# A change to a kernel

A Trainium2 kernel in raw Bass. Each change is traced through the code before it is run; then its result is given, and at the end why.

## The inputs

From the reference program:

~~~python
kernel_name = 'mk_recurrent_d1_jaxref_r8_b1c799'
~~~

The reference program's inputs, by name, type and shape:

~~~text
L0_attn_x: float32 [8, 512, 128]
L0_attn_in_proj: float32 [128, 64]
L0_attn_out_proj: float32 [64, 128]
L0_attn_frequencies: float32 [64]
L0_attn_decays: float32 [64]
L0_attn_ss_W: float32 [128, 128]
L0_attn_ss_b: float32 [128]
L0_attn_gate_W: float32 [128, 128]
L0_attn_gate_b: float32 [128]
L0_attn_fin_W: float32 [128, 128]
L0_attn_fin_b: float32 [128]
L0_ffn_gate_w: float32 [8, 128]
L0_ffn_wg: float32 [8, 64, 128]
L0_ffn_wu: float32 [8, 64, 128]
L0_ffn_wd: float32 [8, 128, 64]
L0_ffn_sg: float32 [64, 128]
L0_ffn_su: float32 [64, 128]
L0_ffn_sd: float32 [128, 64]
~~~

## The kernel

This version passes the check below. Parts that the changes do not touch are left out, as marked.

~~~python
from contextlib import ExitStack
import numpy as np
import concourse.bass as bass
from concourse import mybir
F32 = mybir.dt.float32
F32R = mybir.dt.float32r
BF16 = mybir.dt.bfloat16
I32 = mybir.dt.int32
ALU = mybir.AluOpType
ACT = mybir.ActivationFunctionType
AX = mybir.AxisListType.X
P = 128
B, L, H = 8, 512, 128
C = L // P
NT = B * C
N = 64
E, F = 8, 64
EPS = 1e-5
PAIRS = E // 2
BLOCKS = PAIRS + 1
SHARED = PAIRS
GU = 2 * PAIRS + 1
RING = 2
CH = 16
def columns(*parts):
    at, out = 0, {}
    for name, width in parts:
        out[name] = (at, width)
        at += width
    return out, at
MODE_COLS, MODE_W = columns(("freq", 1), ("decay", 1), ("sign", 1), ("in", H), ("out", H))
EARLY_COLS, EARLY_W = columns(("ident", P), ("router", E))
WIDE_COLS, WIDE_W = columns(("gu", GU * P), ("gate", H), ("wd", BLOCKS * H))
LATE_COLS, LATE_W = columns(("ss", H), ("fin", H), ("ss_b", 1), ("gate_b", 1))
TWO_PI = 6.283185307179586
# ... lines 36 to 38 left out
ROUND = 1.5 * 2.0 ** 23
PI_BELOW = 3.1415925
BIG = 3.0e38
FWD = P + 1
REV = (C - 1) * P
TAB = FWD + REV
def layer(nc, x, modes, early, wide, late, fin_b, ident_bf, select, out):
    ctx = ExitStack()
    with ctx:
        def sb(name, shape, dt=F32):
            return ctx.enter_context(nc.sbuf_tensor(name, shape, dt))
        def sem(name):
            return ctx.enter_context(nc.semaphore(name))
        x_tok = sb("x_tok", [P, B, C, H])
        modes_sb = sb("modes_sb", [P, MODE_W])
        early_sb = sb("early_sb", [P, EARLY_W])
        state = sb("state", [P, C - 1, B, H])
        wide_sb = state[:, :, :, :].rearrange("p c b h -> p (c b h)")[:, 0:WIDE_W]
        late_sb = sb("late_sb", [P, LATE_W])
        fin_b_sb = sb("fin_b_sb", [P, H])
# ... lines 59 to 62 left out
        def part(t, cols, name):
            at, width = cols[name]
            return t[:, at:at + width]
        freq = part(modes_sb, MODE_COLS, "freq")
        decay = part(modes_sb, MODE_COLS, "decay")
# ... lines 68 to 75 left out
        def gu(t, block):
            return t[:, block * P:(block + 1) * P]
        gate_at = WIDE_COLS["gate"][0]
        stats = sb("stats", [P, NT, 6])
        moments = sb("moments", [P, NT, 2])
# ... lines 81 to 84 left out
        xn = sb("xn", [P, B, C, H])
# ... lines 86 to 91 left out
        top = sb("top", [P, NT])
        below = sb("below", [P, NT, E])
        expd = sb("expd", [P, NT, E])
        total = sb("total", [P, NT])
# ... lines 96 to 117 left out
        toeplitz = sb("toeplitz", [P, RING, CH, P])
        inside = sb("inside", [P, 2, 4, P])
        conv = xn
        act_g = sb("act_g", [P, 2, L])
# ... lines 122 to 130 left out
        k_dram = nc.dram_tensor("k_dram", (P, 2 * P), F32, kind="Internal").ap()
        conv_dram = nc.dram_tensor("conv_dram", (H, NT, P), F32, kind="Internal").ap()
        def bank(name):
            return ctx.enter_context(nc.psum_tensor(name, [P, L], F32))
# ... lines 135 to 152 left out
        logits_psum, below_ready, expd_ready = sem("logits_psum"), sem("below_ready"), sem("expd_ready")
        route, mode, parts_cleared = sem("route"), sem("mode"), sem("parts_cleared")
        parts_ready, weight_psum, weight_t_ready = sem("parts_ready"), sem("weight_psum"), sem("weight_t_ready")
        rate_ready, amp_ready, angle_ready, trig_ready = (
            sem("rate_ready"), sem("amp_ready"), sem("angle_ready"), sem("trig_ready"))
        decay_exp_ready = sem("decay_exp_ready")
        mix_ready, table_ready, taps_psum = sem("mix_ready"), sem("table_ready"), sem("taps_psum")
        kpad_ready, decay_t_ready, k_stored = sem("kpad_ready"), sem("decay_t_ready"), sem("k_stored")
        toeplitz_loaded = [sem(f"toeplitz_loaded{i}") for i in range(RING)]
        up_psum, act_g_ready, prod_ready = sem("up_psum"), sem("act_g_ready"), sem("prod_ready")
        bcast_psum, hidden_ready, down_psum = sem("bcast_psum"), sem("hidden_ready"), sem("down_psum")
        g_ready = sem("g_ready")
        hidden_hi_ready, hidden_lo_ready = sem("hidden_hi_ready"), sem("hidden_lo_ready")
        out_raw_ready, out_psum = sem("out_raw_ready"), sem("out_psum")
        inside_psum, inside_ready = sem("inside_psum"), sem("inside_ready")
        conv_loaded = [sem(f"conv_loaded{b}") for b in range(B)]
        inside_moved = [sem(f"inside_moved{i}") for i in range(2)]
        state_psum, state_ready = sem("state_psum"), sem("state_ready")
        gate_psum, gate_ready, inter_psum, conv_ready = (
            sem("gate_psum"), sem("gate_ready"), sem("inter_psum"), sem("conv_ready"))
        ss_psum, ssg_ready, both_ready = sem("ss_psum"), sem("ssg_ready"), sem("both_ready")
        fin_psum, s_g_ready, y_ready = sem("fin_psum"), sem("s_g_ready"), sem("y_ready")
        shift_ready, residual_ready = sem("shift_ready"), sem("residual_ready")
        logits_taken = sem("logits_taken")
        y_stored = [sem(f"y_stored{i}") for i in range(2)]
        STEPS = B * BLOCKS
        def routed_steps(s):
            return s // BLOCKS * PAIRS + min(s % BLOCKS, PAIRS)
        STATES = [(c, half) for c in range(1, C) for half in range(2)]
        JOBS = [
            ("turn", 0), ("route", 0), ("turn", 1), ("route", 1),
        ]
        AT_STEP = {
            1: ("weights", 0), 2: ("turn", 2), 3: ("route", 2), 4: ("weights", 1), 5: ("turn", 3),
            6: ("route", 3), 7: ("turn", 4), 8: ("route", 4), 9: ("weights", 2), 10: ("turn", 5),
            11: ("route", 5), 12: ("turn", 6), 13: ("route", 6), 14: ("turn", 7), 15: ("route", 7),
            16: ("out", 0), 17: ("out", 1), 18: ("weights", 3), 19: ("taps", 0), 20: ("state", 0),
            21: ("out", 2), 22: ("state", 1), 23: ("inside", 0), 24: ("out", 3), 25: ("inside", 1),
            26: ("state", 2), 27: ("inside", 2), 28: ("state", 3), 29: ("out", 4), 30: ("inside", 3),
            31: ("inside", 4), 32: ("state", 4), 33: ("inside", 5), 34: ("out", 5), 35: ("state", 5),
            36: ("inside", 6), 38: ("inside", 7), 39: ("out", 6), STEPS + 3: ("out", 7),
        }
        ALL_JOBS = JOBS + [AT_STEP[s] for s in sorted(AT_STEP)]
        GROUPS = [(0, 1), (1, 1), (2, 2), (4, 4)]
        NORM_AT = {0: ("statistics", 2), 1: ("normalise", 2), 3: ("statistics", 3), 4: ("normalise", 3),
                   5: ("statistics", 4), 6: ("normalise", 4), 8: ("statistics", 5), 9: ("normalise", 5),
                   10: ("statistics", 6), 11: ("normalise", 6), 12: ("statistics", 7), 13: ("normalise", 7)}
        EXP_AT = {6: 2, 15: 3}
        ROUTER_AT = {2: 1, 7: 2, 16: 3}
        MODES_AT = {13: 0, 14: 1, 17: 2, 18: 3}
        LAG = 3
        OUT_AT = {b * BLOCKS + SHARED + LAG + 1: b for b in range(B - 1)}
        def bank_free(eng, job):
            n = ALL_JOBS.index(job)
            if n == 0:
                return
            kind, i = ALL_JOBS[n - 1]
            if kind == "turn":
                eng.wait_ge(xt_hi_ready, i + 1)
            elif kind == "route":
                eng.wait_ge(logits_taken, i + 1)
            elif kind == "weights":
                eng.wait_ge(weight_t_ready, i + 1)
            elif kind == "out":
                eng.wait_ge(g_ready, i + 1)
            elif kind == "taps":
                eng.wait_ge(kpad_ready, 2)
                eng.wait_ge(decay_t_ready, 1)
            elif kind == "inside":
                eng.wait_ge(inside_ready, i + 1)
            else:
                eng.wait_ge(state_ready, i + 1)
        block = ctx.enter_context(nc.Block())
        @block.sync
        def _(sp):
            sp.dma_start(early_sb[:, :], early).then_inc(early_loaded, 16)
            for b in range(B):
                sp.dma_start(x_tok[:, b], x[b].rearrange("(c j) h -> j c h", j=P)).then_inc(x_loaded[b], 16)
                if b == 1:
                    sp.dma_start(wide_sb[:, 0:2 * P], wide[:, 0:2 * P]).then_inc(wide_loaded, 16)
                    sp.dma_start(modes_sb[:, :], modes).then_inc(modes_loaded, 16)
                    sp.dma_start(wide_sb[:, 2 * P:WIDE_W], wide[:, 2 * P:WIDE_W]).then_inc(wide_rest_loaded, 16)
                    sp.dma_start(ident16[:, :], ident_bf).then_inc(select_loaded, 16)
# ... lines 236 to 241 left out
            def load_toeplitz(k):
                if k >= RING:
                    sp.wait_ge(inside_psum, k - RING + 1)
                src = bass.AP(k_dram.tensor, k_dram.offset + k * CH * 2 * P, [[1, P], [2 * P, CH], [1, P]])
                sp.dma_start(toeplitz[:, k % RING], src).then_inc(toeplitz_loaded[k % RING], 16)
            for k in range(RING):
                load_toeplitz(k)
            for k in range(B):
                sp.wait_ge(inside_ready, k + 1)
                sp.dma_start(conv_dram[k * CH:(k + 1) * CH].rearrange("(r q) m i -> (q m) r i", q=4),
                             inside[:, k % 2, :, :]).then_inc(inside_moved[k % 2], 16)
                if k + RING < B:
                    load_toeplitz(k + RING)
# ... lines 255 to 265 left out
        def _(pool):
# ... lines 267 to 271 left out
            pool.wait_ge(consts_ready, 1)
            def root(b):
                pool.wait_ge(spread_ready, b + 1)
                at = slice(b * C, (b + 1) * C)
                pool.tensor_tensor(rstd[:, at], spread[:, at], minus_half[:, :], ALU.pow).then_inc(rstd_ready, 1)
            def low_part(b):
                pool.wait_ge(xt_full_ready, b + 1)
                pool.wait_ge(xt_hi_ready, b + 1)
                pool.tensor_tensor(xt_lo[:, b, :], xt_full[:, b % 2, :], xt_hi[:, b, :].bitcast(F32),
                                   ALU.subtract).then_inc(xt_lo_ready, 1)
            def wide_low_part(n, at, loaded):
                pool.wait_ge(wide_hi_ready, n + 1)
                pool.wait_ge(loaded, 16)
                pool.tensor_tensor(wide_lo[:, at], wide_sb[:, at], wide_hi[:, at].bitcast(F32),
                                   ALU.subtract).then_inc(wide_lo_ready, 1)
            def hidden_low_part(s):
                pool.wait_ge(hidden_hi_ready, s + 1)
                if s >= 3:
                    pool.wait_ge(down_psum, s - 2)
                pool.tensor_tensor(hidden_lo[:, s % 3, :], hidden[:, s % 3, :],
                                   hidden_hi[:, s % 3, :].bitcast(F32), ALU.subtract).then_inc(hidden_lo_ready, 1)
            def residual(b):
                pool.wait_ge(late_loaded, 32)
                pool.wait_ge(g_ready, b + 1)
                if b >= 1:
                    pool.wait_ge(residual_ready, b)
                pool.tensor_tensor(shift[:, :, :], g_all[:, b, :].rearrange("j (c h) -> j c h", c=C),
                                   fin_b_sb[:, :].unsqueeze(1).to_broadcast([P, C, H]), ALU.mult).then_inc(shift_ready, 1)
                pool.wait_ge(shift_ready, b + 1)
                pool.wait_ge(xn_ready, C * (b + 1))
                pool.tensor_tensor(x_tok[:, b], x_tok[:, b], shift[:, :, :], ALU.add).then_inc(residual_ready, 1)
            root(0)
            root(1)
            wide_low_part(0, slice(0, 2 * P), wide_loaded)
            low_part(0)
            low_part(1)
            wide_low_part(1, slice(2 * P, WIDE_W), wide_rest_loaded)
            pool.memset(kpad[:, :], 0.0).then_inc(kpad_ready, 1)
            for s in range(STEPS + LAG):
                if 2 <= s < STEPS + 2:
                    hidden_low_part(s - 2)
                kind, i = AT_STEP.get(s, ("", 0))
                if kind == "turn":
                    low_part(i)
                kind, i = NORM_AT.get(s, ("", 0))
                if kind == "statistics":
                    root(i)
                kind, i = AT_STEP.get(s - 1, ("", 0))
                if kind == "out":
                    residual(i)
            residual(B - 1)
        @block.scalar
        def _(act):
            act.preload_act_table(ACT.Exp)
            def high_part(n, at, loaded):
                act.wait_ge(loaded, 16)
                act.copy(wide_hi[:, at], wide_sb[:, at]).then_inc(wide_hi_ready, 1)
            def take_turned(b):
                act.wait_ge(xt_psum, b + 1)
                if b >= 2:
                    act.wait_ge(logits_psum, b - 1)
                    act.wait_ge(xt_lo_ready, b - 1)
                act.copy(xt_full[:, b % 2, :], ps_side[:, :]).then_inc(xt_full_ready, 1)
                act.copy(xt_hi[:, b, :], ps_side[:, :]).then_inc(xt_hi_ready, 1)
            def exponentials(group):
                b0, n = GROUPS[group]
                act.wait_ge(below_ready, group + 1)
                act.activation(expd[:, b0 * C:(b0 + n) * C, :], below[:, b0 * C:(b0 + n) * C, :],
                               ACT.Exp).then_inc(expd_ready, 1)
            high_part(0, slice(0, 2 * P), wide_loaded)
            take_turned(0)
            exponentials(0)
            take_turned(1)
            act.wait_ge(modes_loaded, 16)
            act.activation(rate[:, :], decay, ACT.Exp).then_inc(decay_exp_ready, 1)
            high_part(1, slice(2 * P, WIDE_W), wide_rest_loaded)
            exponentials(1)
            act.wait_ge(rate_ready, 1)
            act.wait_ge(steps_ready, 2)
            act.activation(amp[:, :], steps[:, :], ACT.Exp, scale=rate[:, 0:1]).then_inc(amp_ready, 1)
            def hidden_high_part(s):
                if s % BLOCKS < SHARED:
                    act.wait_ge(hidden_ready, routed_steps(s) + 1)
                else:
                    act.wait_ge(prod_ready, s + 1)
                if s >= 3:
                    act.wait_ge(down_psum, s - 2)
                act.copy(hidden_hi[:, s % 3, :], hidden[:, s % 3, :]).then_inc(hidden_hi_ready, 1)
            def take_down(b):
                act.wait_ge(down_psum, BLOCKS * (b + 1))
                if b >= 2:
                    act.wait_ge(out_psum, b - 1)
                act.copy(out_raw[:, b % 2, :], ps_o[b % 2][:, :]).then_inc(out_raw_ready, 1)
            def take_out(b):
                act.wait_ge(out_psum, b + 1)
                act.activation(g_all[:, b, :], ps_side[:, :], ACT.Silu).then_inc(g_ready, 1)
            def take_inside(k):
                act.wait_ge(inside_psum, k + 1)
                if k >= 2:
                    act.wait_ge(inside_moved[k % 2], 16 * (k // 2))
                act.copy(inside[:, k % 2, :, :],
                         ps_side[:, :].rearrange("p (r i) -> p r i", r=4)[:, :, ::-1]).then_inc(inside_ready, 1)
            def gate_silu(s):
                act.wait_ge(up_psum, s + 1)
                if s >= 2:
                    act.wait_ge(prod_ready, s - 1)
                if s % BLOCKS < SHARED:
                    act.activation(act_g[:, s % 2, :], ps_g[s % 2][:, :], ACT.Silu).then_inc(act_g_ready, 1)
                else:
                    act.activation(act_g[F:P, s % 2, :], ps_g[s % 2][0:F, :], ACT.Silu).then_inc(act_g_ready, 1)
            for s in range(STEPS + LAG + 1):
                if s < STEPS:
                    gate_silu(s)
                kind, i = AT_STEP.get(s, ("", 0))
                if kind == "turn":
                    take_turned(i)
                if kind == "inside":
                    take_inside(i)
                if kind == "out":
                    if i < B - 1:
                        take_out(i)
                if 2 <= s < STEPS + 2:
                    hidden_high_part(s - 2)
                if s in EXP_AT:
                    exponentials(EXP_AT[s])
                if MODES_AT.get(s) == 2:
                    act.wait_ge(angle_ready, 2)
                    act.wait_ge(consts_ready, 2)
                    act.activation(trig[0:N, :], phase[0:N, :], ACT.Sin, scale=-1.0,
                                   bias=half_pi[0:N, 0:1]).then_inc(trig_ready, 1)
                    act.activation(trig[N:P, :], phase[N:P, :], ACT.Sin).then_inc(trig_ready, 1)
                if s in OUT_AT:
                    take_down(OUT_AT[s])
            take_down(B - 1)
            take_out(B - 1)
            for b in range(B + 1):
                if b < B:
                    act.wait_ge(gate_psum, b + 1)
                    if b >= 2:
                        act.wait_ge(both_ready, b - 1)
                    act.activation(gated[:, b % 2, :], ps_gate[b % 2][:, :], ACT.Gelu,
                                   bias=gate_b).then_inc(gate_ready, 1)
                if b >= 1:
                    act.wait_ge(ss_psum, b)
                    if b >= 3:
                        act.wait_ge(both_ready, b - 2)
                    act.activation(ssg[:, (b - 1) % 2, :], ps_ss[(b - 1) % 2][:, :], ACT.Gelu,
                                   bias=ss_b).then_inc(ssg_ready, 1)
        @block.vector
        def _(dve):
            done = {}
            def link(ins, s):
                done[s.name] = done.get(s.name, 0) + 1
                ins.then_inc(s, 1)
                dve.wait_ge(s, done[s.name])
            def modes_part(n):
                if n == 0:
                    dve.wait_ge(modes_loaded, 16)
                    dve.wait_ge(steps_ready, 2)
                    link(dve.tensor_scalar(omega[:, :], freq, TWO_PI, None, ALU.mult), mode)
                    link(dve.tensor_scalar(phase[:, :], steps[:, :], omega[:, 0:1], None, ALU.mult), mode)
                    link(dve.tensor_scalar(turns[:, :], phase[:, :], 1.0 / TWO_PI, ROUND, ALU.mult, ALU.add), mode)
                    link(dve.tensor_scalar(turns[:, :], turns[:, :], ROUND, None, ALU.subtract), mode)
                elif n == 1:
                    for tp in (TP1, TP2, TP3):
                        link(dve.scalar_tensor_tensor(phase[:, :], turns[:, :], -tp, phase[:, :],
                                                      ALU.mult, ALU.add), mode)
                elif n == 2:
                    link(dve.tensor_scalar(phase[:, :], phase[:, :], PI_BELOW, -PI_BELOW, ALU.min, ALU.max), mode)
                    dve.scalar_tensor_tensor(turns[0:N, :], phase[0:N, :], -1.0, phase[0:N, :], ALU.mult,
                                             ALU.max).then_inc(angle_ready, 1)
                    dve.wait_ge(angle_ready, 1)
                    dve.tensor_copy(phase[0:N, :], turns[0:N, :]).then_inc(angle_ready, 1)
                else:
                    dve.tensor_tensor(mix[:, :], part(modes_sb, MODE_COLS, "in"), part(modes_sb, MODE_COLS, "out"),
                                      ALU.mult).then_inc(mix_ready, 1)
                    dve.wait_ge(mix_ready, 1)
                    dve.tensor_scalar(mix_signed[:, :], mix[:, :], sign, None, ALU.mult).then_inc(mix_ready, 1)
                    dve.wait_ge(trig_ready, 2)
                    dve.wait_ge(amp_ready, 1)
                    dve.tensor_tensor(table[:, :], amp[:, :], trig[:, :], ALU.mult).then_inc(table_ready, 1)
            def statistics(b):
                dve.wait_ge(x_loaded[b], 16)
                for c in range(C):
                    dve.bn_stats(stats[:, b * C + c, :], x_tok[:, b, c, :]).then_inc(stats_ready, 1)
                dve.wait_ge(stats_ready, C * (b + 1))
                for c in range(C):
                    dve.bn_aggr(moments[:, b * C + c, :], stats[:, b * C + c, :]).then_inc(moments_ready, 1)
                dve.wait_ge(moments_ready, C * (b + 1))
                dve.tensor_scalar(spread[:, b * C:(b + 1) * C], moments[:, b * C:(b + 1) * C, 1], EPS, None,
                                  ALU.add).then_inc(spread_ready, 1)
            def normalise(b):
                dve.wait_ge(rstd_ready, b + 1)
                for c in range(C):
                    t = b * C + c
                    dve.tensor_scalar(xn[:, b, c, :], x_tok[:, b, c, :], moments[:, t, 0:1], rstd[:, t:t + 1],
                                      ALU.subtract, ALU.mult).then_inc(xn_ready, 1)
            def take_logits(b):
                dve.wait_ge(logits_psum, b + 1)
                dve.tensor_copy(logits[:, b * C:(b + 1) * C, :].rearrange("p t e -> p (t e)"),
                                ps_side[:, 0:C * E]).then_inc(logits_taken, 1)
            def views(group):
                b0, n = GROUPS[group]
                tiles = slice(b0 * C, (b0 + n) * C)
                return (tiles, lambda t: t[:, tiles, :],
                        lambda t: t[:, tiles].unsqueeze(2).to_broadcast([P, n * C, E]))
            def router_below(group):
                tiles, v, each = views(group)
                dve.wait_ge(logits_taken, sum(GROUPS[group]))
                link(dve.tensor_reduce(top[:, tiles], v(logits), AX, ALU.max), route)
                dve.tensor_tensor(v(below), v(logits), each(top), ALU.subtract).then_inc(below_ready, 1)
            def router_pick(group):
                tiles, v, each = views(group)
                dve.wait_ge(below_ready, group + 1)
                link(dve.scalar_tensor_tensor(v(key), v(below), 0.0, v(rank), ALU.is_ge, ALU.mult), route)
                link(dve.tensor_reduce(best[:, tiles], v(key), AX, ALU.max), route)
                link(dve.tensor_tensor(v(first), v(key), each(best), ALU.is_equal), route)
                link(dve.scalar_tensor_tensor(v(rest), v(first), -BIG, v(below), ALU.mult, ALU.add), route)
                link(dve.tensor_reduce(top[:, tiles], v(rest), AX, ALU.max), route)
                link(dve.tensor_tensor(v(rest), v(rest), each(top), ALU.is_ge), route)
                link(dve.tensor_tensor(v(key), v(rest), v(rank), ALU.mult), route)
                link(dve.tensor_reduce(best[:, tiles], v(key), AX, ALU.max), route)
                link(dve.tensor_tensor(v(second), v(key), each(best), ALU.is_equal), route)
                link(dve.tensor_tensor(v(first), v(first), v(second), ALU.add), route)
            def router_weights(group):
                tiles, v, each = views(group)
                dve.wait_ge(expd_ready, group + 1)
                link(dve.tensor_reduce(total[:, tiles], v(expd), AX, ALU.add), route)
                link(dve.reciprocal(rtotal[:, tiles], total[:, tiles]), route)
                link(dve.tensor_tensor(v(weight), v(expd), v(first), ALU.mult), route)
                link(dve.tensor_tensor(v(weight), v(weight), each(rtotal), ALU.mult), route)
                link(dve.tensor_copy(parts[:, tiles, 0, :], v(weight)), route)
                link(dve.tensor_tensor(v(remain), v(weight), parts[:, tiles, 0, :], ALU.subtract), route)
                link(dve.tensor_copy(parts[:, tiles, 1, :], v(remain)), route)
                link(dve.tensor_tensor(v(remain), v(remain), parts[:, tiles, 1, :], ALU.subtract), route)
                dve.tensor_copy(parts[:, tiles, 2, :], v(remain)).then_inc(parts_ready, 1)
            dve.memset(parts[:, :, 3, :], 0.0).then_inc(parts_cleared, 1)
            dve.wait_ge(rank_ready, 1)
            link(dve.tensor_copy(rank[:, :, :], ranki[:, :, :]), route)
            statistics(0)
            statistics(1)
            normalise(0)
            normalise(1)
            take_logits(0)
            router_below(0)
            router_pick(0)
            take_logits(1)
            router_below(1)
            router_weights(0)
            dve.wait_ge(decay_exp_ready, 1)
            dve.tensor_scalar(rate[:, :], rate[:, :], -1.0, None, ALU.mult).then_inc(rate_ready, 1)
            for s in range(STEPS + 1):
                b, j = divmod(s, BLOCKS)
                def product(s):
                    dve.wait_ge(act_g_ready, s + 1)
                    dve.wait_ge(up_psum, s + 1)
                    if s >= 2:
                        dve.wait_ge(hidden_ready, routed_steps(s - 1))
                    dve.tensor_tensor(prod[:, s % 2, :], act_g[:, s % 2, :], ps_u[s % 2][:, :],
                                      ALU.mult).then_inc(prod_ready, 1)
                def job_result(s):
                    kind, i = AT_STEP.get(s, ("", 0))
                    if kind == "route":
                        take_logits(i)
                    if kind == "weights":
                        b0, n = GROUPS[i]
                        dve.wait_ge(weight_psum, i + 1)
                        dve.tensor_copy(weight_t[:, b0:b0 + n, :].rearrange("p b j -> p (b j)"),
                                        ps_side16[:, 0:n * P]).then_inc(weight_t_ready, 1)
                    if kind == "taps":
                        dve.wait_ge(taps_psum, 1)
                        dve.wait_ge(kpad_ready, 1)
                        dve.tensor_copy(kpad[:, 0:P], ps_side[:, 0:P]).then_inc(kpad_ready, 1)
                        dve.tensor_copy(decay_t[:, :, :].rearrange("p k m -> p (k m)"),
                                        ps_side[:, P:L]).then_inc(decay_t_ready, 1)
                    if kind == "state":
                        c, half = STATES[i]
                        dve.wait_ge(mix_ready, 2)
                        dve.wait_ge(state_psum, i + 1)
                        dve.tensor_tensor(state[:, c - 1, 4 * half:4 * half + 4, :],
                                          ps_side[:, :].rearrange("m (b h) -> m b h", h=H),
                                          mix_signed[:, :].unsqueeze(1).to_broadcast([P, 4, H]),
                                          ALU.mult).then_inc(state_ready, 1)
                def weigh(s):
                    dve.wait_ge(prod_ready, s + 1)
                    dve.wait_ge(bcast_psum, routed_steps(s) + 1)
                    if s >= 3:
                        dve.wait_ge(hidden_lo_ready, s - 2)
                    dve.tensor_tensor(hidden[:, s % 3, :], prod[:, s % 2, :], ps_w[:, :],
                                      ALU.mult).then_inc(hidden_ready, 1)
                def shared_product(s):
                    dve.wait_ge(act_g_ready, s + 1)
                    if s >= 3:
                        dve.wait_ge(hidden_lo_ready, s - 2)
                    dve.tensor_tensor(hidden[F:P, s % 3, :], act_g[F:P, s % 2, :], ps_g[s % 2][F:P, :],
                                      ALU.mult).then_inc(prod_ready, 1)
                if s < STEPS and j < SHARED:
                    product(s)
                if s < STEPS and j == SHARED:
                    shared_product(s)
                job_result(s)
                if s >= 1 and j != 0:
                    weigh(s - 1)
                kind, i = NORM_AT.get(s, ("", 0))
                if kind == "statistics":
                    statistics(i)
                if kind == "normalise":
                    normalise(i)
                if s in EXP_AT:
                    router_below(EXP_AT[s])
                if s in ROUTER_AT:
                    router_pick(ROUTER_AT[s])
                    router_weights(ROUTER_AT[s])
                if s in MODES_AT:
                    modes_part(MODES_AT[s])
            for b in range(B + 2):
                if b < B:
                    dve.wait_ge(inter_psum, b + 1)
                    dve.wait_ge(conv_loaded[b], 16)
                    later = conv[:, b, 1:C, :].rearrange("p c i -> p (c i)")
                    dve.tensor_tensor(later, later, ps_inter[b % 2][:, P:L], ALU.add).then_inc(conv_ready, 1)
                if 1 <= b <= B:
                    k = b - 1
                    dve.wait_ge(gate_ready, k + 1)
                    dve.wait_ge(ssg_ready, k + 1)
                    if k >= 2:
                        dve.wait_ge(fin_psum, k - 1)
                    dve.tensor_tensor(both[:, k % 2, :], gated[:, k % 2, :], ssg[:, k % 2, :],
                                      ALU.mult).then_inc(both_ready, 1)
                if b >= 2:
                    k = b - 2
                    dve.wait_ge(fin_psum, k + 1)
                    dve.tensor_tensor(s_g[:, k % 2, :], ps_fin[k % 2][:, :], g_all[:, k, :],
                                      ALU.mult).then_inc(s_g_ready, 1)
                    dve.wait_ge(s_g_ready, k + 1)
                    dve.wait_ge(residual_ready, k + 1)
                    if k >= 2:
                        dve.wait_ge(y_stored[k % 2], 16 * (k // 2))
                    dve.tensor_tensor(y_out[:, k % 2, :], s_g[:, k % 2, :],
                                      x_tok[:, k].rearrange("j c h -> j (c h)"), ALU.add).then_inc(y_ready, 1)
        @block.tensor
        def _(pe):
            def three(ps, hi, lo, b):
                pe.matmul(ps, hi, xt_hi[:, b, :], start=True, stop=False)
                pe.matmul(ps, lo, xt_hi[:, b, :], start=False, stop=False)
                return pe.matmul(ps, hi, xt_lo[:, b, :], start=False, stop=True)
            def turn_tokens(b):
                pe.wait_ge(xn_ready, C * (b + 1))
                for c in range(C):
                    mm = pe.transpose(ps_side[:, c * P:(c + 1) * P], xn[:, b, c, :], ident)
                mm.then_inc(xt_psum, 1)
            def route_tokens(b):
                pe.wait_ge(xt_full_ready, b + 1)
                for c in range(C):
                    mm = pe.matmul(ps_side[:, c * E:(c + 1) * E], xt_full[:, b % 2, c * P:(c + 1) * P], router,
                                   start=True, stop=True)
                mm.then_inc(logits_psum, 1)
            def turn_weights(group):
                b0, n = GROUPS[group]
                if group == 0:
                    pe.wait_ge(select_loaded, 32)
                    pe.wait_ge(parts_cleared, 1)
                pe.wait_ge(parts_ready, group + 1)
                for i in range(n):
                    b = b0 + i
                    mm = pe.transpose(ps_side16[:, i * P:(i + 1) * P],
                                      parts[:, b * C:(b + 1) * C, :, :].rearrange("p t k e -> p (t k e)"),
                                      ident16[:, :])
                mm.then_inc(weight_psum, 1)
            def up(s):
                b, j = divmod(s, BLOCKS)
                pe.wait_ge(wide_lo_ready, 1 if s == 0 else 2)
                pe.wait_ge(xt_lo_ready, b + 1)
                if s >= 2:
                    pe.wait_ge(prod_ready, s - 1)
                mm = three(ps_g[s % 2][:, :], gu(wide_hi, 2 * j), gu(wide_lo, 2 * j), b)
                if j < SHARED:
                    mm = three(ps_u[s % 2][:, :], gu(wide_hi, 2 * j + 1), gu(wide_lo, 2 * j + 1), b)
                mm.then_inc(up_psum, 1)
            def spread_weights(s):
                b, j = divmod(s, BLOCKS)
                for group, (b0, n) in enumerate(GROUPS):
                    if j == 0 and b == b0:
                        pe.wait_ge(weight_t_ready, group + 1)
                if s:
                    pe.wait_ge(hidden_ready, routed_steps(s))
                for c in range(C):
                    mm = pe.matmul(ps_w[:, c * P:(c + 1) * P], select_sb[:, j, c, :], weight_t[:, b, :],
                                   start=True, stop=True)
                mm.then_inc(bcast_psum, 1)
            def down(s):
                b, j = divmod(s, BLOCKS)
                pe.wait_ge(hidden_hi_ready, s + 1)
                if j == 0 and b >= 2:
                    pe.wait_ge(out_raw_ready, b - 1)
                lo = F if j == SHARED else 0
                at = slice(wd_at + j * H, wd_at + (j + 1) * H)
                ps = ps_o[b % 2][:, :]
                pe.matmul(ps, wide_hi[lo:P, at], hidden_hi[lo:P, s % 3, :], start=(j == 0), stop=False)
                pe.matmul(ps, wide_lo[lo:P, at], hidden_hi[lo:P, s % 3, :], start=False, stop=False)
                pe.wait_ge(hidden_lo_ready, s + 1)
                pe.matmul(ps, wide_hi[lo:P, at], hidden_lo[lo:P, s % 3, :], start=False,
                          stop=(j == SHARED)).then_inc(down_psum, 1)
            def turn_out(b):
                pe.wait_ge(out_raw_ready, b + 1)
                for c in range(C):
                    mm = pe.transpose(ps_side[:, c * P:(c + 1) * P], out_raw[:, b % 2, c * P:(c + 1) * P], ident)
                mm.then_inc(out_psum, 1)
            def taps():
                pe.wait_ge(table_ready, 1)
                pe.wait_ge(mix_ready, 1)
                pe.matmul(ps_side[:, 0:P], mix[0:N, :], table[0:N, TAB - P:TAB], start=True, stop=True)
                for k in range(C - 1):
                    at = FWD + (C - 2 - k) * P
                    mm = pe.transpose(ps_side[:, (k + 1) * P:(k + 2) * P], table[:, at:at + P], ident)
                mm.then_inc(taps_psum, 1)
            def inside_chunks(k):
                pe.wait_ge(toeplitz_loaded[k % RING], 16 * (k // RING + 1))
                for r in range(4):
                    for q in range(4):
                        u = xn[:, :, :, k * CH + 4 * r + q].rearrange("j b c -> j (b c)")
                        mm = pe.matmul(ps_side[32 * q:32 * q + 32, r * P:(r + 1) * P], u,
                                       toeplitz[:, k % RING, 4 * r + q, :], start=True, stop=True,
                                       skip_group_check=True)
                mm.then_inc(inside_psum, 1)
            def chunk_state(i):
                c, half = STATES[i]
                for before in range(c):
                    mm = pe.matmul(ps_side[:, :], decay_t[:, c - 1 - before, :],
                                   xn[:, 4 * half:4 * half + 4, before, :], start=(before == 0),
                                   stop=(before == c - 1))
                mm.then_inc(state_psum, 1)
            def do(job):
                bank_free(pe, job)
                kind, i = job
                if kind == "turn":
                    turn_tokens(i)
                if kind == "route":
                    route_tokens(i)
                if kind == "weights":
                    turn_weights(i)
                if kind == "taps":
                    taps()
                if kind == "out":
                    turn_out(i)
                if kind == "inside":
                    inside_chunks(i)
                if kind == "state":
                    chunk_state(i)
            pe.wait_ge(early_loaded, 16)
            for job in JOBS:
                do(job)
            for s in range(STEPS + LAG):
                if s < STEPS:
                    up(s)
                if s in AT_STEP:
                    do(AT_STEP[s])
                if 1 <= s <= STEPS and (s - 1) % BLOCKS < SHARED:
                    spread_weights(s - 1)
                if s >= LAG:
                    down(s - LAG)
            def gate(b):
                if b < 2:
                    pe.wait_ge(prod_ready, STEPS)
                else:
                    pe.wait_ge(gate_ready, b - 1)
                three(ps_gate[b % 2][:, :], wide_hi[:, gate_at:gate_at + H], wide_lo[:, gate_at:gate_at + H],
                      b).then_inc(gate_psum, 1)
            def inter(b):
                if b == 0:
                    pe.wait_ge(state_ready, len(STATES))
                if b >= 2:
                    pe.wait_ge(conv_ready, b - 1)
                for c in range(1, C):
                    mm = pe.matmul(ps_inter[b % 2][:, c * P:(c + 1) * P], state[:, c - 1, b, :],
                                   table[:, 1:1 + P], start=True, stop=True)
                mm.then_inc(inter_psum, 1)
            def ss(b):
                pe.wait_ge(conv_ready, b + 1)
                if b == 0:
                    pe.wait_ge(hidden_ready, routed_steps(STEPS))
                if b == 1:
                    pe.wait_ge(g_ready, B)
                if b >= 2:
                    pe.wait_ge(ssg_ready, b - 1)
                pe.matmul(ps_ss[b % 2][:, :], ss_w, conv[:, b, :, :].rearrange("p c i -> p (c i)"),
                          start=True, stop=True).then_inc(ss_psum, 1)
            def fin(b):
                pe.wait_ge(both_ready, b + 1)
                if b < 2:
                    pe.wait_ge(out_raw_ready, B)
                else:
                    pe.wait_ge(s_g_ready, b - 1)
                for c in range(C):
                    mm = pe.matmul(ps_fin[b % 2][:, c * P:(c + 1) * P], both[:, b % 2, c * P:(c + 1) * P], fin_w,
                                   start=True, stop=True)
                mm.then_inc(fin_psum, 1)
            for b in range(B + 2):
                if b < B:
                    gate(b)
                    inter(b)
                if b == 0:
                    do(("out", B - 1))
                if 1 <= b <= B:
                    ss(b - 1)
                if b >= 2:
                    fin(b - 2)
def kernel(**inputs):
    import concourse.bacc as bacc
    from concourse.bass_utils import run_bass_kernel_spmd as run
    a = {name: np.asarray(v) for name, v in inputs.items()}
    f32 = np.float32
    def col(v):
        return v.reshape(-1, 1)
    def twice(v):
        return np.concatenate([v, v], axis=0)
    sign = np.concatenate([np.ones((N, 1), f32), -np.ones((N, 1), f32)])
    modes = np.concatenate([
        col(twice(a["L0_attn_frequencies"])), col(twice(a["L0_attn_decays"])), sign,
        twice(a["L0_attn_in_proj"].T), twice(a["L0_attn_out_proj"])], axis=1)
    early = np.concatenate([np.eye(P, dtype=f32), a["L0_ffn_gate_w"].T], axis=1)
    wg, wu = a["L0_ffn_wg"], a["L0_ffn_wu"]
    gus = []
    for j in range(PAIRS):
        for w in (wg, wu):
            gus.append(w[2 * j:2 * j + 2].reshape(P, H).T)
# ... lines 798 to 809 left out
    arrays = {
        "x": a["L0_attn_x"], "modes": modes, "early": early, "wide": wide, "late": late,
        "fin_b": a["L0_attn_fin_b"], "ident_bf": np.eye(P, dtype=bf), "select": select.reshape(P, PAIRS, C, P),
    }
    arrays = {k: np.ascontiguousarray(v) for k, v in arrays.items()}
    nc = bacc.Bacc("TRN2", target_bir_lowering=False, num_devices=1)
    args = [nc.dram_tensor(k, v.shape, mybir.dt.from_np(v.dtype), kind="ExternalInput").ap()
            for k, v in arrays.items()]
    out = nc.dram_tensor("out", (B, L, H), F32, kind="ExternalOutput").ap()
    layer(nc, *args, out)
    r = run(nc, [arrays], core_ids=[0])
    return r.results[0]["out"]
~~~

## The check

Each version is built for the chip and then run in the instruction-level simulator with its race detector on. The run must end, and the outputs must be finite and agree with the reference within bounds. A version can fail by a data race, a semaphore race, a deadlock, NaN or inf, wrong values, a read of memory that it has not written, or a refusal by the build. The simulator fills memory that was never written with NaN and refuses most reads of bytes that still belong to an earlier tile.

## Change 1, to the kernel above

~~~diff
--- before.py
+++ after.py
@@ -178,28 +178,35 @@
         STEPS = B * BLOCKS
         def routed_steps(s):
             return s // BLOCKS * PAIRS + min(s % BLOCKS, PAIRS)
-        STATES = [(c, half) for c in range(1, C) for half in range(2)]
+        STATES = [(c, half) for half in range(2) for c in range(1, C)]
         JOBS = [
             ("turn", 0), ("route", 0), ("turn", 1), ("route", 1),
         ]
         AT_STEP = {
-            1: ("weights", 0), 2: ("turn", 2), 3: ("route", 2), 4: ("weights", 1), 5: ("turn", 3),
-            6: ("route", 3), 7: ("turn", 4), 8: ("route", 4), 9: ("weights", 2), 10: ("turn", 5),
-            11: ("route", 5), 12: ("turn", 6), 13: ("route", 6), 14: ("turn", 7), 15: ("route", 7),
-            16: ("out", 0), 17: ("out", 1), 18: ("weights", 3), 19: ("taps", 0), 20: ("state", 0),
-            21: ("out", 2), 22: ("state", 1), 23: ("inside", 0), 24: ("out", 3), 25: ("inside", 1),
-            26: ("state", 2), 27: ("inside", 2), 28: ("state", 3), 29: ("out", 4), 30: ("inside", 3),
-            31: ("inside", 4), 32: ("state", 4), 33: ("inside", 5), 34: ("out", 5), 35: ("state", 5),
-            36: ("inside", 6), 38: ("inside", 7), 39: ("out", 6), STEPS + 3: ("out", 7),
+            1: ("weights", 0), 3: ("turn", 2), 4: ("route", 2), 5: ("weights", 1), 6: ("turn", 3),
+            7: ("route", 3), 10: ("weights", 2), 11: ("out", 0), 12: ("taps", 0), 13: ("turn", 4),
+            14: ("route", 4), 15: ("state", 0), 16: ("turn", 5), 17: ("route", 5), 18: ("out", 1),
+            19: ("state", 1), 20: ("weights", 3), 21: ("turn", 6), 22: ("route", 6), 23: ("turn", 7),
+            24: ("route", 7), 25: ("out", 2), 26: ("state", 2), 27: ("inside", 0), 28: ("out", 3),
+            29: ("inside", 1), 30: ("weights", 4), 31: ("inside", 2), 32: ("state", 3), 33: ("inside", 3),
+            34: ("out", 4), 35: ("inside", 4), 36: ("state", 4), 37: ("inside", 5), 38: ("state", 5),
+            39: ("inside", 6), 40: ("inside", 7), 41: ("out", 5), 42: ("out", 6), STEPS + 3: ("out", 7),
         }
         ALL_JOBS = JOBS + [AT_STEP[s] for s in sorted(AT_STEP)]
-        GROUPS = [(0, 1), (1, 1), (2, 2), (4, 4)]
-        NORM_AT = {0: ("statistics", 2), 1: ("normalise", 2), 3: ("statistics", 3), 4: ("normalise", 3),
-                   5: ("statistics", 4), 6: ("normalise", 4), 8: ("statistics", 5), 9: ("normalise", 5),
-                   10: ("statistics", 6), 11: ("normalise", 6), 12: ("statistics", 7), 13: ("normalise", 7)}
-        EXP_AT = {6: 2, 15: 3}
-        ROUTER_AT = {2: 1, 7: 2, 16: 3}
-        MODES_AT = {13: 0, 14: 1, 17: 2, 18: 3}
+        GROUPS = [(0, 1), (1, 1), (2, 2), (4, 2), (6, 2)]
+        VECTOR_AT = {
+            0: [("statistics", 2)], 1: [("normalise", 2), ("weigh", 1)], 2: [("statistics", 3)],
+            4: [("normalise", 3), ("modes", 0)], 5: [("modes", 1)], 6: [("modes", 2)],
+            7: [("below", 2), ("pick", 2)], 8: [("pick_second", 2)], 9: [("weigh", 2), ("modes", 3)],
+            10: [("statistics", 4)], 11: [("normalise", 4)], 12: [("statistics", 5)], 13: [("normalise", 5)],
+            14: [("statistics", 6)], 16: [("normalise", 6)],
+            17: [("below", 3), ("pick", 3)], 18: [("pick_second", 3), ("weigh", 3)],
+            20: [("statistics", 7)], 21: [("normalise", 7)],
+            25: [("below", 4), ("pick", 4)], 26: [("pick_second", 4)], 28: [("weigh", 4)],
+        }
+        def steps_of(kind):
+            return {s: i for s, work in VECTOR_AT.items() for k, i in work if k == kind}
+        STATISTICS_AT, BELOW_AT, MODES_AT = steps_of("statistics"), steps_of("below"), steps_of("modes")
         LAG = 3
         OUT_AT = {b * BLOCKS + SHARED + LAG + 1: b for b in range(B - 1)}
         def bank_free(eng, job):
@@ -307,15 +314,14 @@
             low_part(1)
             wide_low_part(1, slice(2 * P, WIDE_W), wide_rest_loaded)
             pool.memset(kpad[:, :], 0.0).then_inc(kpad_ready, 1)
-            for s in range(STEPS + LAG):
+            for s in range(STEPS + LAG + 1):
+                if s in STATISTICS_AT:
+                    root(STATISTICS_AT[s])
                 if 2 <= s < STEPS + 2:
                     hidden_low_part(s - 2)
                 kind, i = AT_STEP.get(s, ("", 0))
                 if kind == "turn":
                     low_part(i)
-                kind, i = NORM_AT.get(s, ("", 0))
-                if kind == "statistics":
-                    root(i)
                 kind, i = AT_STEP.get(s - 1, ("", 0))
                 if kind == "out":
                     residual(i)
@@ -392,8 +398,8 @@
                         take_out(i)
                 if 2 <= s < STEPS + 2:
                     hidden_high_part(s - 2)
-                if s in EXP_AT:
-                    exponentials(EXP_AT[s])
+                if s in BELOW_AT:
+                    exponentials(BELOW_AT[s])
                 if MODES_AT.get(s) == 2:
                     act.wait_ge(angle_ready, 2)
                     act.wait_ge(consts_ready, 2)
@@ -486,6 +492,8 @@
                 link(dve.scalar_tensor_tensor(v(key), v(below), 0.0, v(rank), ALU.is_ge, ALU.mult), route)
                 link(dve.tensor_reduce(best[:, tiles], v(key), AX, ALU.max), route)
                 link(dve.tensor_tensor(v(first), v(key), each(best), ALU.is_equal), route)
+            def router_pick_second(group):
+                tiles, v, each = views(group)
                 link(dve.scalar_tensor_tensor(v(rest), v(first), -BIG, v(below), ALU.mult, ALU.add), route)
                 link(dve.tensor_reduce(top[:, tiles], v(rest), AX, ALU.max), route)
                 link(dve.tensor_tensor(v(rest), v(rest), each(top), ALU.is_ge), route)
@@ -515,8 +523,11 @@
             take_logits(0)
             router_below(0)
             router_pick(0)
+            router_pick_second(0)
             take_logits(1)
             router_below(1)
+            router_pick(1)
+            router_pick_second(1)
             router_weights(0)
             dve.wait_ge(decay_exp_ready, 1)
             dve.tensor_scalar(rate[:, :], rate[:, :], -1.0, None, ALU.mult).then_inc(rate_ready, 1)
@@ -572,18 +583,21 @@
                 job_result(s)
                 if s >= 1 and j != 0:
                     weigh(s - 1)
-                kind, i = NORM_AT.get(s, ("", 0))
-                if kind == "statistics":
-                    statistics(i)
-                if kind == "normalise":
-                    normalise(i)
-                if s in EXP_AT:
-                    router_below(EXP_AT[s])
-                if s in ROUTER_AT:
-                    router_pick(ROUTER_AT[s])
-                    router_weights(ROUTER_AT[s])
-                if s in MODES_AT:
-                    modes_part(MODES_AT[s])
+                for kind, i in VECTOR_AT.get(s, []):
+                    if kind == "statistics":
+                        statistics(i)
+                    if kind == "normalise":
+                        normalise(i)
+                    if kind == "below":
+                        router_below(i)
+                    if kind == "pick":
+                        router_pick(i)
+                    if kind == "pick_second":
+                        router_pick_second(i)
+                    if kind == "weigh":
+                        router_weights(i)
+                    if kind == "modes":
+                        modes_part(i)
             for b in range(B + 2):
                 if b < B:
                     dve.wait_ge(inter_psum, b + 1)
@@ -721,18 +735,9 @@
             pe.wait_ge(early_loaded, 16)
             for job in JOBS:
                 do(job)
-            for s in range(STEPS + LAG):
-                if s < STEPS:
-                    up(s)
-                if s in AT_STEP:
-                    do(AT_STEP[s])
-                if 1 <= s <= STEPS and (s - 1) % BLOCKS < SHARED:
-                    spread_weights(s - 1)
-                if s >= LAG:
-                    down(s - LAG)
             def gate(b):
                 if b < 2:
-                    pe.wait_ge(prod_ready, STEPS)
+                    pe.wait_ge(prod_ready, STEPS - 1 + b)
                 else:
                     pe.wait_ge(gate_ready, b - 1)
                 three(ps_gate[b % 2][:, :], wide_hi[:, gate_at:gate_at + H], wide_lo[:, gate_at:gate_at + H],
@@ -766,9 +771,25 @@
                     mm = pe.matmul(ps_fin[b % 2][:, c * P:(c + 1) * P], both[:, b % 2, c * P:(c + 1) * P], fin_w,
                                    start=True, stop=True)
                 mm.then_inc(fin_psum, 1)
+            for s in range(STEPS + LAG):
+                if s < STEPS:
+                    up(s)
+                if s == STEPS:
+                    gate(0)
+                if s == STEPS + 1:
+                    inter(0)
+                if s == STEPS + 2:
+                    gate(1)
+                if s in AT_STEP:
+                    do(AT_STEP[s])
+                if 1 <= s <= STEPS and (s - 1) % BLOCKS < SHARED:
+                    spread_weights(s - 1)
+                if s >= LAG:
+                    down(s - LAG)
             for b in range(B + 2):
-                if b < B:
+                if 2 <= b < B:
                     gate(b)
+                if 1 <= b < B:
                     inter(b)
                 if b == 0:
                     do(("out", B - 1))
~~~

### Trace

1. Hunks in order.
 - `STATES` becomes half-major.
 - `AT_STEP` gets new steps and a fifth `weights` job; it drives `ps_side`/`ps_side16` and `bank_free`.
 - `GROUPS` has five entries. `VECTOR_AT` replaces `NORM_AT`, `EXP_AT`, `ROUTER_AT` and the old `MODES_AT`.
 - Pool runs one more trip, and `root` moves to the head of the step.
 - ACT's `exponentials` follows `BELOW_AT`.
 - `router_pick` is split in two, and group 1's picks move ahead of the loop.
 - DVE dispatches the `VECTOR_AT` list.
 - PE: `gate(0)`, `inter(0)` and `gate(1)` move into the step loop at 40, 41 and 42, and gate's wait becomes `STEPS - 1 + b`.

2. Half-major states. State 0, 1, 2 are (1,0), (2,0), (3,0) at steps 15, 19, 26; state 3, 4, 5 are (1,1), (2,1), (3,1) at 32, 36, 38. `chunk_state` reads `xn[:, 4*half:4*half+4, before, :]`. Half 0 needs batches 0 to 3. PE's turn 3 at step 6 already waited `xn_ready` 16. Half 1 needs 4 to 7; turn 7 at step 23 waited 32. `inside` 0 at step 27 reads every batch, also after 23. The DVE writer uses the same `STATES[i]`, and `inter(0)` waits `state_ready` 6.

3. `state` overlays `wide_sb`. Could the write at step 15 hit bytes still being read? ACT's `high_part` and Pool's `wide_low_part` are the readers. `up(1)` waits `wide_lo_ready` 2, each of which followed `wide_hi_ready`, and DVE's write waits `state_psum`, issued by PE after that. Ordered.

4. `decay_t`, `mix` and `table` are needed earlier. `MODES_AT` is {4:0, 5:1, 6:2, 9:3}. DVE step 6 gives `angle_ready` 2; ACT step 6 runs the two Sin instructions; DVE step 9 waits `trig_ready` 2 and `amp_ready` 1 and gives `table_ready`. PE taps at 12 waits that and `mix_ready`. Does ACT's wait at step 6 form a cycle? DVE before modes 2 needs `act_g` 7, which ACT issues first in step 6, and `weigh(5)`, which needs `spread_weights(5)` on PE after turn 3. Turn 3 needs `xn_ready` 16 from DVE step 4. No arc returns to ACT's Sin. State 0 at 15 reads `decay_t`; `bank_free` for turn 4 at 13 already waited `decay_t_ready` 1.

5. Bank `ps_side` rotation. PE executes jobs in sorted step order, and ("out", 7) at key 43 lies outside `range(43)`, so it is done once, at final b = 0. Its predecessor is ("out", 6), giving `g_ready` 7. Each job's consumer step equals its PE step: route, weights, taps and state on DVE (last at 38, loop to 40); turn, out and inside on ACT (last at 42, loop to 43). The wait after taps covers both copies. Every bank reuse has a matching wait.

6. Out jobs. `OUT_AT` puts `take_down(b)` at 5b+8: 8, 13, 18, 23, 28, 33, 38. Outs stand at 11, 18, 25, 28, 34, 41, 42, each later. Reverse direction: `take_down(b)` waits `out_psum` b-1. For b = 2 at 18, out 0 was at 11; b = 3 at 23, out 1 at 18; b = 4 at 28, out 2 at 25; b = 5 at 33, out 3 at 28; b = 6 at 38, out 4 at 34; b = 7 after the loop, out 5 at 41. The tightest pair has three steps, so no cycle. PE `down(10)` at step 13 waits `out_raw_ready` 1 from ACT step 8.

7. Turns against `up`. Turns 2 to 7 are at 3, 6, 13, 16, 21, 23; `up` first needs those batches at 10, 15, 20, 25, 30, 35. Normalise is at 1, 4, 11, 13, 16, 21, always before the turn. The two-slot `xt_full` is guarded by `logits_psum` b-1 and `xt_lo_ready` b-1; turns and routes alternate, so both are earlier.

8. Router groups. Group 2: `sum((2,2))` = 4 logits, route 3 at 7, below at 7 after `job_result(7)`, pick_second 8, weigh 9, weights 10, first spread of s = 10 at PE step 11. Group 3: sum 6, route 5 at 17, weigh 18, weights 20, spread of 20 at 21. Group 4: sum 8, route 7 at 24, below 25, weigh 28, weights 30, spread of 30 at 31. Group 1 is picked before the loop, weighed at 1, turned at 5, spread at 6. Group 0 is also picked twice before its `router_weights(0)`. Does the split lose a dependency? `first` leaves `router_pick` through `link`, which waits on DVE, so `router_pick_second` reads it complete; slices are per group. The Trainium skill's VectorE page says the pipe drain does not make a same-engine read-after-write safe; `link` supplies the semaphore wait. `expd_ready` is counted in order: two before the loop, then 7, 17, 25.

9. Pool `root` now precedes `hidden_low_part(s-2)`. Does DVE need that Pool step before its statistics? At s, `weigh(s-1)` waits `hidden_lo_ready` s-3, produced at Pool step s-2; a `shared_product(s)` waits s-2, produced at Pool step s-1 (s = 14). PE's preceding `down(s-4)` needs s-3. All are earlier Pool steps. For s = 12, taps waits `g_ready` 1 from ACT step 11, which needs no Pool step 12. So the reordering cannot lock. `rstd_ready` counts stay 0 to 7 in sequence.

10. Pool residuals. `residual(0)` moves from step 17 to 12; it waits `late_loaded` 32. The late load's issue is in left-out lines. In the passing order, DVE `shared_product(19)` waits `hidden_lo_ready` 17, which Pool produces after `residual(0)`, and that precedes taps' DVE copy; so the late load did not depend on taps. Trip s = 43 picks up `AT_STEP[42]`, `residual(6)`, and batch 7 follows. Each batch occurs once; `x_tok[:, b]` is written only after `xn_ready` C*(b+1).

11. The relaxed gate wait. The declarations of `ps_gate` and `ps_inter` are left out. The printed waits (ss on `hidden_ready` and `g_ready`, fin on `out_raw_ready`) suggest that gate and inter take the pairs used by `ps_g` and `ps_u`. With parity kept, `gate(0)` meets slot 0, whose last trip is s = 38; `prod_ready` 39 means `product(38)` has read `ps_u[0]`, after `act_g_ready` 39, so ACT has left `ps_g[0]`. `inter(0)` is again slot 0. `gate(1)` waits 40, when `shared_product(39)` has left `ps_g[1]`; `inter(1)` comes later. Either assignment of the two pairs holds; only a parity-crossing alias would break it.

12. Late order on PE. s = 40: gate 0, inside 7, `down(37)`; 41: inter 0, out 5, `down(38)`; 42: gate 1, out 6, `down(39)`. `inter(0)` needs DVE step 38 only. The final loop starts gate at 2 and inter at 1, so counts run 1 to 8. `gate(2)` waits `gate_ready` 1, which ACT gives after `take_out(7)`; out 7 was issued at b = 0. No cycle. `late_sb` for ACT's bias is ordered by the chain late load, `residual(0)`, `hidden_lo_ready`, PE, `gate_psum`.

13. The conv load into `xn`: its waits are left out. State 5 (38) still precedes inside 7 (40) on PE, as it preceded before (35 and 38), so a wait on the final inside still covers all `xn` readers. Toeplitz loads need only `inside_psum` and earlier moves; back-to-back insides 6 and 7 merely stall.

14. Weighing: no fault found. The riskiest new access is `gate(0)` writing its bank at step 40, closed by `pe.wait_ge(prod_ready, STEPS - 1 + b)` under kept parity. The remaining doubt is a buffer alias in unseen lines. The forecast is a pass.

Verdict before the run: it passes the check (chance of passing: 85 in 100).

### Result

The version passed the check.

## Why change 1 passed

A near version read memory that it had not written, or went out of bounds:

~~~text
RuntimeError: Attempt to read data for sbuf tensor xn (id: 22) accessed memory that's partially uninitialized
~~~

From that version to this one:

~~~diff
--- before.py
+++ after.py
@@ -179,5 +179,5 @@
         def routed_steps(s):
             return s // BLOCKS * PAIRS + min(s % BLOCKS, PAIRS)
-        STATES = [(c, half) for c in range(1, C) for half in range(2)]
+        STATES = [(c, half) for half in range(2) for c in range(1, C)]
         JOBS = [
             ("turn", 0), ("route", 0), ("turn", 1), ("route", 1),
@@ -315,5 +315,5 @@
             wide_low_part(1, slice(2 * P, WIDE_W), wide_rest_loaded)
             pool.memset(kpad[:, :], 0.0).then_inc(kpad_ready, 1)
-            for s in range(STEPS + LAG):
+            for s in range(STEPS + LAG + 1):
                 if s in STATISTICS_AT:
                     root(STATISTICS_AT[s])
@@ -736,16 +736,7 @@
             for job in JOBS:
                 do(job)
-            for s in range(STEPS + LAG):
-                if s < STEPS:
-                    up(s)
-                if s in AT_STEP:
-                    do(AT_STEP[s])
-                if 1 <= s <= STEPS and (s - 1) % BLOCKS < SHARED:
-                    spread_weights(s - 1)
-                if s >= LAG:
-                    down(s - LAG)
             def gate(b):
                 if b < 2:
-                    pe.wait_ge(prod_ready, STEPS)
+                    pe.wait_ge(prod_ready, STEPS - 1 + b)
                 else:
                     pe.wait_ge(gate_ready, b - 1)
@@ -781,7 +772,23 @@
                                    start=True, stop=True)
                 mm.then_inc(fin_psum, 1)
+            for s in range(STEPS + LAG):
+                if s < STEPS:
+                    up(s)
+                if s == STEPS:
+                    gate(0)
+                if s == STEPS + 1:
+                    inter(0)
+                if s == STEPS + 2:
+                    gate(1)
+                if s in AT_STEP:
+                    do(AT_STEP[s])
+                if 1 <= s <= STEPS and (s - 1) % BLOCKS < SHARED:
+                    spread_weights(s - 1)
+                if s >= LAG:
+                    down(s - LAG)
             for b in range(B + 2):
-                if b < B:
+                if 2 <= b < B:
                     gate(b)
+                if 1 <= b < B:
                     inter(b)
                 if b == 0:
~~~

The easiest place to break is `chunk_state`, which reads `xn[:, 4 * half:4 * half + 4, before, :]` and has no `xn_ready` wait of its own. It relies on earlier waits on the PE queue. The rule comes from the code's order, and the message confirms it.

With `for half in range(2) for c in range(1, C)`, the jobs at steps 15, 19 and 26 read batches 0 to 3, whose `xn_ready` 16 turn 3 awaited at step 6. Half 1 starts at step 32, after turn 7 at step 23 awaited `xn_ready` 32.

The near version keeps the c-major list, so state 1 is (1, 1) at step 19 and reads batches 4 to 7. `normalise(7)` stands at DVE step 21, behind DVE's own `dve.wait_ge(state_psum, i + 1)` of step 19, so batch 7 cannot be written before that read. Batches 4 to 6 are written by then, which fits "partially uninitialized". The message names only `xn`, so the reader is likely state 1's matmul.

In the kernel before the change the same c-major list was safe: turn 7 stood at step 14 and awaited `xn_ready` 32 before state 1 at step 22.

On a chip. No chip run of this version is shown, and a pass in the simulator leaves that open.

The trace in hindsight. Step 2 decided it: it closes half 1 through turn 7's `xn_ready` 32. Step 14 nevertheless calls `gate(0)` the riskiest access.

Step 9, "`rstd_ready` counts stay 0 to 7": the batch indices are 0 to 7, and the semaphore reaches 1 to 8.

Step 13, "Toeplitz loads need only `inside_psum` and earlier moves": the loads from k = 2 on also stand behind `sp.wait_ge(inside_ready, k + 1)`, so load 7 follows `inside_ready` 6.

Steps 10, 11 and 13 rested partly on left-out lines: the late load, the `ps_gate` and `ps_inter` declarations, and the conv load's waits. Step 11's aliasing was a guess. The pass settles for the simulator that none of these fails; the actual bank layout stays unseen.

To carry over. When jobs are rescheduled and a job's index maps to data through a list such as `STATES`, recompute which batches each job reads at its new step, and find the earlier wait on the same queue that covers the last of them.
